# Per-tile layout of the transposed-embedding buffer `embT`, with its own zero pad per tile, and the `hot_moved` counts that follow it

A Trainium2 kernel in raw Bass, reviewed for correctness before it was run.

## The reference

~~~python
import numpy as np
import jax
import jax.numpy as jnp
def _softmax(x, axis=-1):
    return jax.nn.softmax(x, axis=axis)
def _gelu(x):
    return jax.nn.gelu(x, approximate=True)
def _silu(x):
    return jax.nn.silu(x)
def _sigmoid(x):
    return jax.nn.sigmoid(x)
def _layernorm(x, axis=-1, eps=1e-05):
    m = jnp.mean(x, axis=axis, keepdims=True)
    v = jnp.var(x, axis=axis, keepdims=True)
    return (x - m) / jnp.sqrt(v + eps)
def _scatter_add(tgt, idx, src, axis=0):
    return tgt.at[idx].add(src)
def _segment_sum(src, seg, n):
    return jax.ops.segment_sum(src, seg, n)
kernel_name = 'mk_dlrm_tower_d1_rec_r8_f6bb90'
def setup_inputs(seed: int=0):
    np.random.seed(seed)
    _w = jnp.asarray
    def _rec_inputs():
        import jax
        import jax.numpy as jnp
        _tk = jax.random.key(seed)
        ids = jnp.stack([jax.random.randint(jax.random.fold_in(_tk, 200 + f), (2048,), 0, v, jnp.int32) for f, v in enumerate([1000, 12500, 1000, 125000, 1250, 1000, 1000, 12500, 1000, 1000, 1250, 12500, 1000, 12500, 1000, 1250, 1000, 1000, 1250, 1000, 1000, 1000, 12500, 1000, 1250, 1000])], axis=1)
        tbl_0 = 0.05 * jax.random.normal(jax.random.fold_in(_tk, 500 + 0), (1000, 128), jnp.float32)
        tbl_1 = 0.05 * jax.random.normal(jax.random.fold_in(_tk, 500 + 1), (12500, 128), jnp.float32)
        tbl_2 = 0.05 * jax.random.normal(jax.random.fold_in(_tk, 500 + 2), (1000, 128), jnp.float32)
        tbl_3 = 0.05 * jax.random.normal(jax.random.fold_in(_tk, 500 + 3), (125000, 128), jnp.float32)
        tbl_4 = 0.05 * jax.random.normal(jax.random.fold_in(_tk, 500 + 4), (1250, 128), jnp.float32)
        tbl_5 = 0.05 * jax.random.normal(jax.random.fold_in(_tk, 500 + 5), (1000, 128), jnp.float32)
        tbl_6 = 0.05 * jax.random.normal(jax.random.fold_in(_tk, 500 + 6), (1000, 128), jnp.float32)
        tbl_7 = 0.05 * jax.random.normal(jax.random.fold_in(_tk, 500 + 7), (12500, 128), jnp.float32)
        tbl_8 = 0.05 * jax.random.normal(jax.random.fold_in(_tk, 500 + 8), (1000, 128), jnp.float32)
        tbl_9 = 0.05 * jax.random.normal(jax.random.fold_in(_tk, 500 + 9), (1000, 128), jnp.float32)
        tbl_10 = 0.05 * jax.random.normal(jax.random.fold_in(_tk, 500 + 10), (1250, 128), jnp.float32)
        tbl_11 = 0.05 * jax.random.normal(jax.random.fold_in(_tk, 500 + 11), (12500, 128), jnp.float32)
        tbl_12 = 0.05 * jax.random.normal(jax.random.fold_in(_tk, 500 + 12), (1000, 128), jnp.float32)
        tbl_13 = 0.05 * jax.random.normal(jax.random.fold_in(_tk, 500 + 13), (12500, 128), jnp.float32)
        tbl_14 = 0.05 * jax.random.normal(jax.random.fold_in(_tk, 500 + 14), (1000, 128), jnp.float32)
        tbl_15 = 0.05 * jax.random.normal(jax.random.fold_in(_tk, 500 + 15), (1250, 128), jnp.float32)
        tbl_16 = 0.05 * jax.random.normal(jax.random.fold_in(_tk, 500 + 16), (1000, 128), jnp.float32)
        tbl_17 = 0.05 * jax.random.normal(jax.random.fold_in(_tk, 500 + 17), (1000, 128), jnp.float32)
        tbl_18 = 0.05 * jax.random.normal(jax.random.fold_in(_tk, 500 + 18), (1250, 128), jnp.float32)
        tbl_19 = 0.05 * jax.random.normal(jax.random.fold_in(_tk, 500 + 19), (1000, 128), jnp.float32)
        tbl_20 = 0.05 * jax.random.normal(jax.random.fold_in(_tk, 500 + 20), (1000, 128), jnp.float32)
        tbl_21 = 0.05 * jax.random.normal(jax.random.fold_in(_tk, 500 + 21), (1000, 128), jnp.float32)
        tbl_22 = 0.05 * jax.random.normal(jax.random.fold_in(_tk, 500 + 22), (12500, 128), jnp.float32)
        tbl_23 = 0.05 * jax.random.normal(jax.random.fold_in(_tk, 500 + 23), (1000, 128), jnp.float32)
        tbl_24 = 0.05 * jax.random.normal(jax.random.fold_in(_tk, 500 + 24), (1250, 128), jnp.float32)
        tbl_25 = 0.05 * jax.random.normal(jax.random.fold_in(_tk, 500 + 25), (1000, 128), jnp.float32)
        _rk = jax.random.fold_in(_tk, 7)
        r_dense_output = -0.000520686 + 1.00062 * jax.random.normal(jax.random.fold_in(_rk, 101), (2048, 128), jnp.float32)
        W_top1 = 0.0405887 * jax.random.normal(jax.random.fold_in(_tk, 801), (607, 512), jnp.float32)
        W_top2 = 0.0441942 * jax.random.normal(jax.random.fold_in(_tk, 802), (512, 256), jnp.float32)
        W_top3 = 0.0625 * jax.random.normal(jax.random.fold_in(_tk, 803), (256, 1), jnp.float32)
        b_top1 = jnp.zeros((512,), jnp.float32)
        b_top2 = jnp.zeros((256,), jnp.float32)
        return (r_dense_output, ids, tbl_0, tbl_1, tbl_2, tbl_3, tbl_4, tbl_5, tbl_6, tbl_7, tbl_8, tbl_9, tbl_10, tbl_11, tbl_12, tbl_13, tbl_14, tbl_15, tbl_16, tbl_17, tbl_18, tbl_19, tbl_20, tbl_21, tbl_22, tbl_23, tbl_24, tbl_25, W_top1, b_top1, W_top2, b_top2, W_top3)
    r_dense_output, ids, tbl_0, tbl_1, tbl_2, tbl_3, tbl_4, tbl_5, tbl_6, tbl_7, tbl_8, tbl_9, tbl_10, tbl_11, tbl_12, tbl_13, tbl_14, tbl_15, tbl_16, tbl_17, tbl_18, tbl_19, tbl_20, tbl_21, tbl_22, tbl_23, tbl_24, tbl_25, W_top1, b_top1, W_top2, b_top2, W_top3 = _rec_inputs()
    def _L0_rec_setup():
        import jax, jax.numpy as jnp
        import numpy as np
        B, NUM_SPARSE, D = (2048, 26, 128)
        key = jax.random.key(seed)
        k1, k2 = jax.random.split(key)
        dense_output = jax.random.normal(k1, (B, D), dtype=jnp.float32)
        embeddings = jax.random.normal(k2, (B, NUM_SPARSE, D), dtype=jnp.float32)
        return {'dense_output': dense_output, 'embeddings': embeddings}
    _L0_rec_all = _L0_rec_setup()
    _L0_rec_in = {k: v for k, v in _L0_rec_all.items() if k in ()}
    del _L0_rec_all
    return {'r_dense_output': r_dense_output, 'ids': ids, 'tbl_0': tbl_0, 'tbl_1': tbl_1, 'tbl_2': tbl_2, 'tbl_3': tbl_3, 'tbl_4': tbl_4, 'tbl_5': tbl_5, 'tbl_6': tbl_6, 'tbl_7': tbl_7, 'tbl_8': tbl_8, 'tbl_9': tbl_9, 'tbl_10': tbl_10, 'tbl_11': tbl_11, 'tbl_12': tbl_12, 'tbl_13': tbl_13, 'tbl_14': tbl_14, 'tbl_15': tbl_15, 'tbl_16': tbl_16, 'tbl_17': tbl_17, 'tbl_18': tbl_18, 'tbl_19': tbl_19, 'tbl_20': tbl_20, 'tbl_21': tbl_21, 'tbl_22': tbl_22, 'tbl_23': tbl_23, 'tbl_24': tbl_24, 'tbl_25': tbl_25, 'W_top1': W_top1, 'b_top1': b_top1, 'W_top2': W_top2, 'b_top2': b_top2, 'W_top3': W_top3}
def reference(r_dense_output, ids, tbl_0, tbl_1, tbl_2, tbl_3, tbl_4, tbl_5, tbl_6, tbl_7, tbl_8, tbl_9, tbl_10, tbl_11, tbl_12, tbl_13, tbl_14, tbl_15, tbl_16, tbl_17, tbl_18, tbl_19, tbl_20, tbl_21, tbl_22, tbl_23, tbl_24, tbl_25, W_top1, b_top1, W_top2, b_top2, W_top3):
    import jax
    import jax.numpy as jnp
    def _L0_rec_ref(dense_output, embeddings):
        import jax, jax.numpy as jnp
        import numpy as np
        B, NUM_SPARSE, D = (2048, 26, 128)
        combined = jnp.concatenate([dense_output[:, None, :], embeddings], axis=1)
        interactions = jnp.einsum('bfd,bgd->bfg', combined, combined)
        F = combined.shape[1]
        iu, ju = jnp.triu_indices(F, k=1)
        interactions_flat = interactions[:, iu, ju]
        return jnp.concatenate([dense_output, interactions_flat], axis=1)
    e = jnp.stack([tbl_0[ids[:, 0]], tbl_1[ids[:, 1]], tbl_2[ids[:, 2]], tbl_3[ids[:, 3]], tbl_4[ids[:, 4]], tbl_5[ids[:, 5]], tbl_6[ids[:, 6]], tbl_7[ids[:, 7]], tbl_8[ids[:, 8]], tbl_9[ids[:, 9]], tbl_10[ids[:, 10]], tbl_11[ids[:, 11]], tbl_12[ids[:, 12]], tbl_13[ids[:, 13]], tbl_14[ids[:, 14]], tbl_15[ids[:, 15]], tbl_16[ids[:, 16]], tbl_17[ids[:, 17]], tbl_18[ids[:, 18]], tbl_19[ids[:, 19]], tbl_20[ids[:, 20]], tbl_21[ids[:, 21]], tbl_22[ids[:, 22]], tbl_23[ids[:, 23]], tbl_24[ids[:, 24]], tbl_25[ids[:, 25]]], axis=1)
    z = _L0_rec_ref(r_dense_output, e)
    z = z.reshape(z.shape[0], -1)
    h = jnp.concatenate([z, r_dense_output], axis=1)
    h = jnp.maximum(h @ W_top1 + b_top1, 0.0)
    h = jnp.maximum(h @ W_top2 + b_top2, 0.0)
    y = h @ W_top3
    return y
_drawn_inputs = setup_inputs
def setup_inputs(seed=0):
    import zlib
    import numpy as np
    out = dict(_drawn_inputs(seed))
    spreads = {'b_top1': (0.0, 0.1), 'b_top2': (0.0, 0.1)}
    factors = {}
    for name, (base, spread) in spreads.items():
        noise = np.random.default_rng([zlib.crc32(name.encode()), seed]).standard_normal(out[name].shape)
        drawn = base * np.exp(spread * noise) if base else spread * noise
        out[name] = jnp.asarray(drawn.astype(out[name].dtype))
    for name, factor in factors.items():
        out[name] = (out[name] * factor).astype(out[name].dtype)
    return out
~~~

## The kernel before

This version read memory that it had not written, or went out of bounds:

~~~text
RuntimeError: Attempt to read data for sbuf tensor embT (id: 10) accessed memory that's partially uninitialized
~~~

~~~python
import concourse.bass as bass
from concourse import mybir
from contextlib import ExitStack
TILE, TILES, QUADS = 128, 2, 4
ONE_HOT = 6
def dlrm_tower_kernel(nc, dense, ids, ids_hot, tables, tables_hot, w_top1, b_top1, w_top2, b_top2, w_top3, out):
    fp32 = mybir.dt.float32
    fp32r = mybir.dt.float32r
    i32 = mybir.dt.int32
    ALU = mybir.AluOpType
    ACT = mybir.ActivationFunctionType
    P = 128
    D = dense.shape[1]
    B = dense.shape[0]
    NX = len(tables_hot)
    NGV = len(tables) + 1
    F = NGV + NX
    J, Q = QUADS, 32
    N = P * TILES
    R = TILES * Q
    U = B // N
    GROUPS = [range(g, min(g + 4, NGV)) for g in range(0, NGV, 4)]
    NG = len(GROUPS)
    QB = 16
    NP = F * (F - 1) // 2
    ZC = 3
    ZP = NP // ZC
    OFF = [f * (F - 1) - f * (f - 1) // 2 for f in range(F)]
    H1, H2 = w_top1.shape[1], w_top2.shape[1]
    M1, M2 = H1 // P, H2 // P
    V = tables_hot[0].shape[0]
    VC = 8
    VP = V // VC
    ORDER = [("T", 0), ("O", 0), ("V", 0), ("O", 1), ("Z", 0), ("G", (0, 0)), ("O", 2), ("L1", 0),
             ("G", (0, 1)), ("T", 1), ("L1", 1), ("O", 3), ("G", (1, 0)), ("L2", 0), ("O", 4),
             ("G", (1, 1)), ("L2", 1), ("O", 5), ("L3", 0)]
    assert NX % 2 == 0 and NX == 6 and TILES * NG % 2 == 0 and NP % ZC == 0 and V == VC * VP
    assert M1 == 4 and M2 == 2 and U * N == B and U > 3
    VB = 4
    VF = [range(f, min(f + 2 * VB, F - 1)) for f in range(0, F - 1, 2 * VB)]
    assert F % 2 == 1
    V0, Z0 = 0, len(VF)
    L10 = Z0 + ZC
    L20 = L10 + 2
    L30 = L20 + 2
    NB = L30 + 1
    assert NB % 2 == 0
    ctx = ExitStack()
    with ctx:
        def sb_(name, shape, dt=fp32):
            return ctx.enter_context(nc.sbuf_tensor(name, shape, dt))
        def sem(name):
            return ctx.enter_context(nc.semaphore(name))
        idx = [sb_(f"idx{s}", [P, NGV - 1], i32) for s in range(2)]
        emb = [sb_(f"emb{s}", [P, NGV, D]) for s in range(2)]
        embT = sb_("embT", [P, N * F + 32 - F])
        hotT = sb_("hotT", [P, NX, N])
        idx_hot = sb_("idx_hot", [P, NX, N], i32)
        row_i = sb_("row_i", [P, VC], i32)
        row = sb_("row", [P, VC])
        hot = [sb_(f"hot{s}", [VP, VC, N], fp32r) for s in range(2)]
        tab_hi = sb_("tab_hi", [VP, NX, VC, D], fp32r)
        tab_lo = sb_("tab_lo", [VP, NX, VC, D], fp32r)
        stage = [sb_(f"stage{s}", [P, VC * D]) for s in range(2)]
        denseT = sb_("denseT", [P, J, R])
        dense_hi = sb_("dense_hi", [P, N], fp32r)
        dense_lo = sb_("dense_lo", [P, N], fp32r)
        gram = sb_("gram", [P, F, R])
        pairs = sb_("pairs", [R, J, NP])
        pairs_hi = sb_("pairs_hi", [ZP, ZC, N], fp32r)
        pairs_lo = sb_("pairs_lo", [ZP, ZC, N], fp32r)
        h1 = sb_("h1", [P, M1, N])
        h1_hi = sb_("h1_hi", [P, M1, N], fp32r)
        h1_lo = sb_("h1_lo", [P, M1, N], fp32r)
        h2 = sb_("h2", [P, M2, N])
        y = sb_("y", [1, N])
        wz_hi = sb_("wz_hi", [ZP, ZC, H1], fp32r)
        wz_lo = sb_("wz_lo", [ZP, ZC, H1], fp32r)
        wd = sb_("wd", [P, H1])
        wd_hi = sb_("wd_hi", [P, H1], fp32r)
        wd_lo = sb_("wd_lo", [P, H1], fp32r)
        w2_hi = sb_("w2_hi", [P, M1, H2], fp32r)
        w2_lo = sb_("w2_lo", [P, M1, H2], fp32r)
        w3 = sb_("w3", [P, M2])
        b1 = sb_("b1", [P, M1])
        b2 = sb_("b2", [P, M2])
        ident = sb_("ident", [P, P])
        def bank(name):
            return ctx.enter_context(nc.psum_tensor(name, [P, 512], fp32))
        tp = [bank(f"tp{i}") for i in range(2)]
        op = bank("op")
        ip = bank("ip")
        gp = [bank(f"gp{i}") for i in range(2)]
        wp = [bank(f"wp{i}") for i in range(2)]
        s_ident = sem("s_ident")
        s_zero = sem("s_zero")
        s_pad = sem("s_pad")
        s_rowi = sem("s_rowi")
        s_row = sem("s_row")
        s_stage = [sem(f"s_stage{s}") for s in range(2)]
        s_hi = sem("s_hi")
        s_lo = sem("s_lo")
        s_wd = sem("s_wd")
        s_small = sem("s_small")
        s_idx = [sem(f"s_idx{s}") for s in range(2)]
        s_dense = [sem(f"s_dense{s}") for s in range(2)]
        s_emb = [[sem(f"s_emb{s}_{g}") for g in range(NG)] for s in range(2)]
        s_idx_hot = sem("s_idx_hot")
        ip_full = sem("ip_full")
        hot_made = sem("hot_made")
        op_full = sem("op_full")
        op_free = sem("op_free")
        hot_moved = sem("hot_moved")
        tp_full = [sem(f"tp_full{b}") for b in range(2)]
        tp_free = [sem(f"tp_free{b}") for b in range(2)]
        gp_full = [sem(f"gp_full{b}") for b in range(2)]
        gp_free = [sem(f"gp_free{b}") for b in range(2)]
        wp_full = [sem(f"wp_full{b}") for b in range(2)]
        wp_free = [sem(f"wp_free{b}") for b in range(2)]
        dense_hi_done = sem("dense_hi_done")
        h1_half = sem("h1_half")
        dense_cut = sem("dense_cut")
        pairs_cut = sem("pairs_cut")
        h1_cut = sem("h1_cut")
        h1_done = sem("h1_done")
        s_out = sem("s_out")
        TU = TILES * NG // 2
        GU = TILES
        WU = NB // 2
        def wait(eng, semaphore, value):
            if not isinstance(value, int) or value > 0:
                eng.wait_ge(semaphore, value)
        def units(eng, unit):
            unit(0)
            with eng.Fori(1, U - 2) as u:
                unit(u)
            unit(U - 2)
            unit(U - 1)
        def before(u, a):
            return not isinstance(u, int) or 0 <= u + a < U
        STAGED = NX + 3
        block = ctx.enter_context(nc.Block())
        @block.sync
        def _(sp):
            def load_tile(u, t):
                at = u * N + t * P
                sp.dma_start(idx[t][:, :], ids[bass.ds(at, P), :]).then_inc(s_idx[t], 16)
                sp.dma_start(emb[t][:, 0, :], dense[bass.ds(at, P), :]).then_inc(s_dense[t], 16)
            def load_idx_hot(v):
                sp.dma_start(idx_hot[:, :, :], ids_hot[bass.ds(v, 1), :].to_broadcast([P, NX * N])
                             .rearrange("p (x n) -> p x n", n=N)).then_inc(s_idx_hot, 16)
            load_tile(0, 0)
            load_idx_hot(0)
            load_tile(0, 1)
            for k in range(STAGED):
                s = k % 2
                if k >= 2:
                    sp.wait_ge(s_lo, k - 1)
                if k < NX:
                    sp.dma_start(stage[s][0:VP, :], tables_hot[k].rearrange("(p c) d -> p (c d)", c=VC)).then_inc(s_stage[s], 16)
                elif k == NX:
                    sp.dma_start(stage[s][0:ZP, :], w_top1[D:D + 2 * ZP, :].rearrange("(c p) n -> p c n", p=ZP)
                                 ).then_inc(s_stage[s], 16)
                elif k == NX + 1:
                    sp.dma_start(stage[s][0:ZP, 0:H1], w_top1[D + 2 * ZP:D + NP, :]).then_inc(s_stage[s], 16)
                else:
                    sp.dma_start(stage[s][:, :], w_top2.rearrange("(k p) n -> p k n", p=P)).then_inc(s_stage[s], 16)
            sp.wait_ge(s_lo, STAGED - 1)
            s = STAGED % 2
            sp.dma_start(stage[s][:, 0:H1], w_top1[0:D, :]).then_inc(s_stage[s], 16)
            sp.dma_start(stage[s][:, H1:2 * H1], w_top1[D + NP:, :]).then_inc(s_stage[s], 16)
            sp.dma_start(w3[:, :], w_top3).then_inc(s_small, 16)
            sp.dma_start(b1[:, :], b_top1).then_inc(s_small, 16)
            sp.dma_start(b2[:, :], b_top2).then_inc(s_small, 16)
            sp.wait_ge(hot_made, NX)
            load_idx_hot(1)
            def unit(u):
                if before(u, 1):
                    for t in range(TILES):
                        for b in range(2):
                            sp.wait_ge(tp_full[b], u * TU + ((t + 1) * NG + 1 - b) // 2)
                        load_tile(u + 1, t)
                if before(u, 2):
                    sp.wait_ge(ip_full, (u + 1) * NX)
                    load_idx_hot(u + 2)
            units(sp, unit)
        @block.gpsimd
        def _(pool):
            nc.gpsimd.memset(ident[:, :], 0.0).then_inc(s_zero, 1)
            nc.gpsimd.iota(row_i[:, :], [[1, VC]], base=0, channel_multiplier=VC).then_inc(s_rowi, 1)
            nc.gpsimd.memset(embT[:, N * F:], 0.0).then_inc(s_pad, 1)
            pool.wait_ge(s_zero, 1)
            nc.gpsimd.affine_select(out=ident[:, :], in_=ident[:, :], compare_op=ALU.not_equal, fill=1.0,
                                    base=0, pattern=[[-1, P]], channel_multiplier=1).then_inc(s_ident, 1)
            pool.wait_ge(s_rowi, 1)
            nc.gpsimd.tensor_copy(row[:, :], row_i[:, :]).then_inc(s_row, 1)
            turned = [pool.alloc_register(f"turned{b}") for b in range(2)]
            for b in range(2):
                pool.reg_mov(turned[b], 1)
            def unit(u):
                for t in range(TILES):
                    pool.wait_ge(s_idx[t], u * 16 + 16)
                    for g, vectors in enumerate(GROUPS):
                        b = (t * NG + g) % 2
                        if isinstance(u, int):
                            wait(pool, tp_full[b], (u - 1) * TU + (t * NG + g) // 2 + 1 if u else 0)
                        else:
                            pool.wait_ge(tp_full[b], turned[b])
                            pool.reg_add(turned[b], turned[b], 1)
                        for f in vectors:
                            if f:
                                nc.gpsimd.indirect_dma_start(
                                    emb[t][:, f, :], None, tables[f - 1],
                                    bass.IndirectOffsetOnAxis(ap=idx[t][:, f - 1:f], axis=0),
                                ).then_inc(s_emb[t][g], 16)
            units(pool, unit)
        def part(k):
            s = stage[k % 2]
            if k < NX:
                return s[0:VP, :], tab_hi[:, k, :, :], tab_lo[:, k, :, :]
            if k == NX:
                return s[0:ZP, :], wz_hi[:, 0:2, :], wz_lo[:, 0:2, :]
            if k == NX + 1:
                return s[0:ZP, 0:H1], wz_hi[:, 2, :], wz_lo[:, 2, :]
            if k == NX + 2:
                return s[:, :], w2_hi[:, :, :], w2_lo[:, :, :]
            return wd[:, :], wd_hi[:, :], wd_lo[:, :]
        def flat(ap):
            return ap if len(ap.shape) == 2 else ap.rearrange("p a b -> p (a b)")
        def embT_of(f, n, at, size):
            return embT[:, 0:N * F].rearrange("p (b f) -> p f b", f=F)[:, f:f + n, at:at + size]
        def copy_pairs(copy, b, vectors):
            for i, f in enumerate(vectors):
                lot = slice(i % 2 * R, i % 2 * R + R)
                last = copy(pairs[:, :, OFF[f]:OFF[f] + F - 1 - f],
                            wp[b][lot, i // 2 * P:(i // 2 + 1) * P].rearrange("p (j f) -> p j f", f=32)[:, :, f + 1:F])
            return last
        @block.vector
        def _(dve):
            def make_hot(v, k):
                n = v * NX + k
                wait(dve, op_full, n - 1)
                if isinstance(v, int) and v == 0:
                    indices = idx_hot[0:VP, k, :]
                else:
                    dve.wait_ge(ip_full, n - NX + 1)
                    indices = ip[0:VP, 0:N]
                for c in range(VC):
                    last = nc.vector.tensor_scalar(hot[k % 2][:, c, :], indices, row[0:VP, c:c + 1], None, ALU.is_equal)
                last.then_inc(hot_made, 1)
            def cut(k):
                src, hi, lo = part(k)
                dve.wait_ge(s_hi, k + 1)
                nc.vector.tensor_tensor(flat(lo), flat(src), flat(hi).bitcast(fp32), ALU.subtract).then_inc(s_lo, 1)
            dve.wait_ge(s_row, 1)
            dve.wait_ge(s_idx_hot, 16)
            for k in range(NX):
                make_hot(0, k)
                cut(k)
            for k in range(NX, STAGED):
                cut(k)
            dve.wait_ge(s_stage[STAGED % 2], 16 * (STAGED // 2 + 2))
            s = stage[STAGED % 2]
            nc.vector.tensor_tensor(wd[:, :], s[:, 0:H1], s[:, H1:2 * H1], ALU.add).then_inc(s_wd, 1)
            cut(STAGED)
            make_hot(1, 0)
            make_hot(1, 1)
            def unit(u):
                dve.wait_ge(op_free, (u + 1) * NX)
                if before(u, -1):
                    dve.wait_ge(gp_full[1], u * GU)
                nc.vector.tensor_copy(embT_of(NGV, NX, 0, N), hotT[:, :, :]).then_inc(hot_moved, 1)
                if before(u, -1):
                    cut_dense(u - 1)
                for step, a in ORDER:
                    if step == "O" and before(u, 1):
                        if a + 2 < NX:
                            make_hot(u + 1, a + 2)
                        elif before(u, 2):
                            make_hot(u + 2, a + 2 - NX)
                    elif before(u, -1):
                        tower(u - 1, step, a)
            def cut_dense(u):
                for b in range(2):
                    dve.wait_ge(tp_free[b], (u + 1) * TU)
                src = denseT[:, :, :].rearrange("p j r -> p (j r)")
                nc.vector.tensor_copy(dense_hi[:, :], src).then_inc(dense_hi_done, 1)
                dve.wait_ge(dense_hi_done, u + 1)
                nc.vector.tensor_tensor(dense_lo[:, :], src, dense_hi[:, :].bitcast(fp32), ALU.subtract).then_inc(dense_cut, 1)
            def tower(u, step, a):
                if step == "V":
                    for i, vectors in enumerate(VF):
                        if (V0 + i) % 2 == 0:
                            dve.wait_ge(wp_full[0], u * WU + (V0 + i) // 2 + 1)
                            copy_pairs(nc.vector.tensor_copy, 0, vectors).then_inc(wp_free[0], 1)
                elif step == "Z":
                    for c in range(ZC):
                        b = (Z0 + c) % 2
                        dve.wait_ge(pairs_cut, u * ZC + c + 1)
                        nc.vector.tensor_tensor(pairs_lo[:, c, :], wp[b][0:ZP, 0:N], pairs_hi[:, c, :].bitcast(fp32),
                                                ALU.subtract).then_inc(wp_free[b], 1)
                elif step == "L1":
                    dve.wait_ge(h1_cut, u * 2 + a + 1)
                    half = slice(2 * a, 2 * a + 2)
                    nc.vector.tensor_tensor(flat(h1_lo[:, half, :]), flat(h1[:, half, :]),
                                            flat(h1_hi[:, half, :]).bitcast(fp32), ALU.subtract).then_inc(h1_done, 1)
            units(dve, unit)
            for step, a in ORDER:
                if step in ("V", "Z", "L1"):
                    if step == "V":
                        cut_dense(U - 1)
                    tower(U - 1, step, a)
        @block.scalar
        def _(act):
            def copy(dst, src):
                return nc.scalar.activation(dst, src, ACT.Copy)
            def indices(v, k):
                n = v * NX + k
                act.wait_ge(hot_made, n)
                if k == 0:
                    act.wait_ge(s_idx_hot, v * 16 + 16)
                copy(ip[0:VP, 0:N], idx_hot[0:VP, k, :]).then_inc(ip_full, 1)
            def cut(k):
                src, hi, _ = part(k)
                if k < STAGED:
                    act.wait_ge(s_stage[k % 2], 16 * (k // 2 + 1))
                else:
                    act.wait_ge(s_wd, 1)
                copy(flat(hi), src).then_inc(s_hi, 1)
            def looked_up(v, k):
                n = v * NX + k
                act.wait_ge(op_full, n + 1)
                copy(hotT[:, k, :], op[:, 0:N]).then_inc(op_free, 1)
            for k in range(NX):
                cut(k)
                if k:
                    looked_up(0, k - 1)
            looked_up(0, NX - 1)
            for k in range(NX, STAGED + 1):
                cut(k)
            indices(1, 0)
            indices(1, 1)
            act.wait_ge(s_small, 48)
            def unit(u):
                if before(u, -1):
                    act.wait_ge(hot_moved, u + 1)
                    act.wait_ge(dense_cut, u)
                else:
                    act.wait_ge(hot_moved, 1)
                for step, a in ORDER:
                    if step == "T":
                        for g, vectors in enumerate(GROUPS):
                            n = a * NG + g
                            b = n % 2
                            act.wait_ge(tp_full[b], u * TU + n // 2 + 1)
                            if g == 0:
                                copy(denseT[:, :, a * Q:(a + 1) * Q],
                                     tp[b][:, 0:P].rearrange("p (j q) -> p j q", q=Q))
                            copy(embT_of(vectors[0], len(vectors), a * P, P),
                                 tp[b][:, 0:len(vectors) * P].rearrange("p (f b) -> p f b", b=P)
                                 ).then_inc(tp_free[b], 1)
                    elif step == "G":
                        t, b = a
                        act.wait_ge(gp_full[b], u * GU + t + 1)
                        at = t * Q + b * QB
                        copy(gram[:, :, at:at + QB].rearrange("p f r -> p r f"),
                             gp[b][:, 0:QB * F].rearrange("p (q f) -> p q f", f=F)).then_inc(gp_free[b], 1)
                    elif step == "O":
                        if before(u, 1):
                            looked_up(u + 1, a)
                            if a + 2 < NX:
                                indices(u + 1, a + 2)
                            elif before(u, 2):
                                indices(u + 2, a + 2 - NX)
                    elif before(u, -1):
                        tower(u - 1, step, a)
            def tower(u, step, a):
                if step == "V":
                    for i, vectors in enumerate(VF):
                        if (V0 + i) % 2 == 1:
                            act.wait_ge(wp_full[1], u * WU + (V0 + i) // 2 + 1)
                            copy_pairs(copy, 1, vectors).then_inc(wp_free[1], 1)
                elif step == "Z":
                    for c in range(ZC):
                        n = Z0 + c
                        act.wait_ge(wp_full[n % 2], u * WU + n // 2 + 1)
                        copy(pairs_hi[:, c, :], wp[n % 2][0:ZP, 0:N]).then_inc(pairs_cut, 1)
                elif step == "L1":
                    n = L10 + a
                    act.wait_ge(wp_full[n % 2], u * WU + n // 2 + 1)
                    for i in range(2):
                        m = 2 * a + i
                        last = nc.scalar.activation(h1[:, m, :], wp[n % 2][:, i * N:(i + 1) * N], ACT.Relu, bias=b1[:, m:m + 1])
                        last.then_inc([h1_half, wp_free[n % 2]][i], 1)
                    act.wait_ge(h1_half, u * 2 + a + 1)
                    act.wait_ge(wp_free[n % 2], u * WU + n // 2 + 1)
                    half = slice(2 * a, 2 * a + 2)
                    copy(flat(h1_hi[:, half, :]), flat(h1[:, half, :])).then_inc(h1_cut, 1)
                elif step == "L2":
                    n = L20 + a
                    act.wait_ge(wp_full[n % 2], u * WU + n // 2 + 1)
                    nc.scalar.activation(h2[:, a, :], wp[n % 2][:, 0:N], ACT.Relu, bias=b2[:, a:a + 1]).then_inc(wp_free[n % 2], 1)
                elif step == "L3":
                    n = L30
                    act.wait_ge(wp_full[n % 2], u * WU + n // 2 + 1)
                    wait(act, s_out, u * 16)
                    copy(y[:, :], wp[n % 2][0:1, 0:N]).then_inc(wp_free[n % 2], 1)
                    act.wait_ge(wp_free[n % 2], u * WU + n // 2 + 1)
                    act.dma_start(out[bass.ds(u * N, N), :].rearrange("n o -> o n"), y[:, :]).then_inc(s_out, 16)
            units(act, unit)
            for step, a in ORDER:
                if step in ("V", "Z", "L1", "L2", "L3"):
                    tower(U - 1, step, a)
            act.wait_ge(s_out, U * 16)
        @block.tensor
        def _(pe):
            def look_up(v, k):
                n = v * NX + k
                pe.wait_ge(hot_made, n + 1)
                wait(pe, op_free, n)
                if isinstance(v, int) and v == 0:
                    pe.wait_ge(s_lo, k + 1)
                for c in range(VC):
                    for part_of in (tab_hi, tab_lo):
                        last = nc.tensor.matmul(op[:, 0:N], part_of[:, k, c, :], hot[k % 2][:, c, :],
                                                start=(c == 0 and part_of is tab_hi),
                                                stop=(c == VC - 1 and part_of is tab_lo))
                last.then_inc(op_full, 1)
            def products(o, terms):
                all_ = [m for w_hi, w_lo, x_hi, x_lo in terms for m in ((w_hi, x_hi), (w_hi, x_lo), (w_lo, x_hi))]
                for i, (w, x) in enumerate(all_):
                    last = nc.tensor.matmul(o, w, x, start=(i == 0), stop=(i == len(all_) - 1))
                return last
            for k in range(NX):
                look_up(0, k)
            pe.wait_ge(s_ident, 1)
            pe.wait_ge(s_pad, 1)
            def unit(u):
                for step, a in ORDER:
                    if step == "T":
                        for g, vectors in enumerate(GROUPS):
                            n = a * NG + g
                            b = n % 2
                            if g == 0:
                                pe.wait_ge(s_dense[a], u * 16 + 16)
                            rows = 16 * len([f for f in vectors if f])
                            pe.wait_ge(s_emb[a][g], u * rows + rows)
                            wait(pe, tp_free[b], u * TU + n // 2)
                            for i, f in enumerate(vectors):
                                last = nc.tensor.transpose(tp[b][:, i * P:(i + 1) * P], emb[a][:, f, :], ident[:, :])
                            last.then_inc(tp_full[b], 1)
                    elif step == "G":
                        t, b = a
                        if b == 0:
                            for i in range(2):
                                pe.wait_ge(tp_free[i], u * TU + ((t + 1) * NG + 1 - i) // 2)
                            pe.wait_ge(hot_moved, u + 1)
                        wait(pe, gp_free[b], u * GU + t)
                        for j in range(J):
                            for q in range(QB):
                                at = (t * P + j * Q + b * QB + q) * F
                                last = nc.tensor.matmul(gp[b][32 * j:32 * j + 32, q * F:(q + 1) * F],
                                                        embT[:, at:at + 32], embT[:, at:at + F],
                                                        start=True, stop=True)
                        last.then_inc(gp_full[b], 1)
                    elif step == "O":
                        if before(u, 1):
                            look_up(u + 1, a)
                    elif before(u, -1):
                        tower(u - 1, step, a)
            turned = pe.alloc_register("turned")
            pe.reg_mov(turned, Z0 // 2)
            def tower(u, step, a):
                if step == "V":
                    for b in range(2):
                        pe.wait_ge(gp_free[b], (u + 1) * GU)
                    for i, vectors in enumerate(VF):
                        b = (V0 + i) % 2
                        wait(pe, wp_free[b], u * WU + (V0 + i) // 2)
                        for k, f in enumerate(vectors[::2]):
                            last = nc.tensor.transpose(wp[b][:, k * P:(k + 1) * P],
                                                       gram[:, f:f + 2, :].rearrange("p f r -> p (f r)"), ident[:, :])
                        last.then_inc(wp_full[b], 1)
                elif step == "Z":
                    pe.wait_ge(wp_free[1], u * WU + Z0 // 2)
                    for c in range(ZC):
                        b = (Z0 + c) % 2
                        if b == 0:
                            value = (Z0 + c) // 2
                            if isinstance(u, int):
                                pe.wait_ge(wp_free[0], u * WU + value)
                            else:
                                pe.wait_ge(wp_free[0], turned)
                                pe.reg_add(turned, turned, 1 if c == 0 else WU - 1)
                        for j in range(J):
                            last = nc.tensor.transpose(wp[b][0:ZP, j * R:(j + 1) * R],
                                                       pairs[:, j, c * ZP:(c + 1) * ZP], ident[0:R, 0:R])
                        last.then_inc(wp_full[b], 1)
                elif step == "L1":
                    n = L10 + a
                    if a == 0:
                        pe.wait_ge(s_lo, STAGED + 1)
                        for b in range(2):
                            pe.wait_ge(wp_free[b], u * WU + (L10 + 1 - b) // 2)
                        pe.wait_ge(dense_cut, u + 1)
                    wait(pe, wp_free[n % 2], u * WU + n // 2)
                    for i in range(2):
                        cols = slice((2 * a + i) * P, (2 * a + i + 1) * P)
                        last = products(wp[n % 2][:, i * N:(i + 1) * N],
                                        [(wd_hi[:, cols], wd_lo[:, cols], dense_hi[:, :], dense_lo[:, :])]
                                        + [(wz_hi[:, c, cols], wz_lo[:, c, cols], pairs_hi[:, c, :], pairs_lo[:, c, :])
                                           for c in range(ZC)])
                    last.then_inc(wp_full[n % 2], 1)
                elif step == "L2":
                    n = L20 + a
                    pe.wait_ge(h1_done, u * 2 + 2)
                    wait(pe, wp_free[n % 2], u * WU + n // 2)
                    cols = slice(a * P, (a + 1) * P)
                    products(wp[n % 2][:, 0:N], [(w2_hi[:, k, cols], w2_lo[:, k, cols], h1_hi[:, k, :], h1_lo[:, k, :])
                                                 for k in range(M1)]).then_inc(wp_full[n % 2], 1)
                elif step == "L3":
                    n = L30
                    for b in range(2):
                        pe.wait_ge(wp_free[b], u * WU + (L30 + 1 - b) // 2)
                    for k in range(M2):
                        last = nc.tensor.matmul(wp[n % 2][0:1, 0:N], w3[:, k:k + 1], h2[:, k, :],
                                                start=(k == 0), stop=(k == M2 - 1))
                    last.then_inc(wp_full[n % 2], 1)
            units(pe, unit)
            for step, a in ORDER:
                if step in ("V", "Z", "L1", "L2", "L3"):
                    tower(U - 1, step, a)
def in_tiles(a):
    q = TILE // QUADS
    a = a.reshape(a.shape[0] // (TILE * TILES), QUADS, TILES, q, a.shape[1])
    return a.transpose(0, 2, 1, 3, 4).reshape(-1, a.shape[4])
def kernel(**inputs):
    import numpy as np
    import concourse.bacc as bacc
    from concourse.bass_utils import run_bass_kernel_spmd
    nc = bacc.Bacc("TRN2", target_bir_lowering=False, num_devices=1)
    arrays = {}
    def feed(name, a):
        a = np.ascontiguousarray(a)
        arrays[f"in_{name}"] = a
        return nc.dram_tensor(f"in_{name}", a.shape, mybir.dt.from_np(a.dtype), kind="ExternalInput").ap()
    n_tables = inputs["ids"].shape[1]
    by_size = sorted(range(n_tables), key=lambda i: inputs[f"tbl_{i}"].shape[0])
    one_hot = sorted(by_size[:ONE_HOT])
    gathered = [i for i in range(n_tables) if i not in one_hot]
    order = [0] + [i + 1 for i in gathered + one_hot]
    n_vectors, width = n_tables + 1, inputs["r_dense_output"].shape[1]
    row_of, row = {}, width
    for f in range(n_vectors):
        for g in range(f + 1, n_vectors):
            row_of[f, g] = row
            row += 1
    pair_rows = [row_of[min(order[a], order[b]), max(order[a], order[b])]
                 for a in range(n_vectors) for b in range(a + 1, n_vectors)]
    w_top1 = np.asarray(inputs["W_top1"])
    w_top1 = w_top1[list(range(width)) + pair_rows + list(range(row, w_top1.shape[0]))]
    ids_rows = in_tiles(np.asarray(inputs["ids"]))
    unit = TILE * TILES
    ids_hot = ids_rows[:, one_hot].reshape(-1, unit, ONE_HOT).transpose(0, 2, 1).reshape(-1, ONE_HOT * unit)
    by_partition = [np.asarray(inputs[n]).reshape(-1, TILE).T for n in ("b_top1", "b_top2", "W_top3")]
    dense = feed("dense", in_tiles(np.asarray(inputs["r_dense_output"])))
    ids = feed("ids", ids_rows[:, gathered])
    hot = feed("ids_hot", ids_hot)
    tables = [feed(f"tbl_{i}", np.asarray(inputs[f"tbl_{i}"])) for i in gathered]
    tables_hot = [feed(f"tbl_{i}", np.asarray(inputs[f"tbl_{i}"])) for i in one_hot]
    w1 = feed("W_top1", w_top1)
    w2 = feed("W_top2", np.asarray(inputs["W_top2"]))
    b1, b2, w3 = (feed(n, a) for n, a in zip(("b_top1", "b_top2", "W_top3"), by_partition))
    out = nc.dram_tensor("out_y", (dense.shape[0], 1), mybir.dt.float32, kind="ExternalOutput").ap()
    dlrm_tower_kernel(nc, dense, ids, hot, tables, tables_hot, w1, b1, w2, b2, w3, out)
    r = run_bass_kernel_spmd(nc, [arrays], core_ids=[0])
    return r.results[0]["out_y"]
~~~

## The change

The Gram step multiplies 32 columns of `embT` per sample so that each matmul fills a whole 32-partition quadrant of PSUM, five columns more than the 27 features. The buffer is now split into one section per tile, each ending in five zeroed columns, so a tile's last sample reads its own pad and does not depend on the next tile. The copy of the looked-up vectors is made per tile, and `hot_moved` counts two per unit. The tensor engine can then wait for only the tile it is about to use.

~~~diff
--- before.py
+++ after.py
@@ -52,9 +52,9 @@
         def sem(name):
             return ctx.enter_context(nc.semaphore(name))
         idx = [sb_(f"idx{s}", [P, NGV - 1], i32) for s in range(2)]
         emb = [sb_(f"emb{s}", [P, NGV, D]) for s in range(2)]
-        embT = sb_("embT", [P, N * F + 32 - F])
+        embT = sb_("embT", [P, TILES, P * F + 32 - F])
         hotT = sb_("hotT", [P, NX, N])
         idx_hot = sb_("idx_hot", [P, NX, N], i32)
         row_i = sb_("row_i", [P, VC], i32)
         row = sb_("row", [P, VC])
@@ -187,9 +187,9 @@
         @block.gpsimd
         def _(pool):
             nc.gpsimd.memset(ident[:, :], 0.0).then_inc(s_zero, 1)
             nc.gpsimd.iota(row_i[:, :], [[1, VC]], base=0, channel_multiplier=VC).then_inc(s_rowi, 1)
-            nc.gpsimd.memset(embT[:, N * F:], 0.0).then_inc(s_pad, 1)
+            nc.gpsimd.memset(embT[:, :, P * F:], 0.0).then_inc(s_pad, 1)
             pool.wait_ge(s_zero, 1)
             nc.gpsimd.affine_select(out=ident[:, :], in_=ident[:, :], compare_op=ALU.not_equal, fill=1.0,
                                     base=0, pattern=[[-1, P]], channel_multiplier=1).then_inc(s_ident, 1)
             pool.wait_ge(s_rowi, 1)
@@ -226,10 +226,10 @@
                 return s[:, :], w2_hi[:, :, :], w2_lo[:, :, :]
             return wd[:, :], wd_hi[:, :], wd_lo[:, :]
         def flat(ap):
             return ap if len(ap.shape) == 2 else ap.rearrange("p a b -> p (a b)")
-        def embT_of(f, n, at, size):
-            return embT[:, 0:N * F].rearrange("p (b f) -> p f b", f=F)[:, f:f + n, at:at + size]
+        def embT_of(f, n, t):
+            return embT[:, t, 0:P * F].rearrange("p (b f) -> p f b", f=F)[:, f:f + n, :]
         def copy_pairs(copy, b, vectors):
             for i, f in enumerate(vectors):
                 lot = slice(i % 2 * R, i % 2 * R + R)
                 last = copy(pairs[:, :, OFF[f]:OFF[f] + F - 1 - f],
@@ -268,9 +268,10 @@
             def unit(u):
                 dve.wait_ge(op_free, (u + 1) * NX)
                 if before(u, -1):
                     dve.wait_ge(gp_full[1], u * GU)
-                nc.vector.tensor_copy(embT_of(NGV, NX, 0, N), hotT[:, :, :]).then_inc(hot_moved, 1)
+                for t in range(TILES):
+                    nc.vector.tensor_copy(embT_of(NGV, NX, t), hotT[:, :, t * P:(t + 1) * P]).then_inc(hot_moved, 1)
                 if before(u, -1):
                     cut_dense(u - 1)
                 for step, a in ORDER:
                     if step == "O" and before(u, 1):
@@ -342,12 +343,12 @@
             indices(1, 1)
             act.wait_ge(s_small, 48)
             def unit(u):
                 if before(u, -1):
-                    act.wait_ge(hot_moved, u + 1)
+                    act.wait_ge(hot_moved, (u + 1) * TILES)
                     act.wait_ge(dense_cut, u)
                 else:
-                    act.wait_ge(hot_moved, 1)
+                    act.wait_ge(hot_moved, TILES)
                 for step, a in ORDER:
                     if step == "T":
                         for g, vectors in enumerate(GROUPS):
                             n = a * NG + g
@@ -355,9 +356,9 @@
                             act.wait_ge(tp_full[b], u * TU + n // 2 + 1)
                             if g == 0:
                                 copy(denseT[:, :, a * Q:(a + 1) * Q],
                                      tp[b][:, 0:P].rearrange("p (j q) -> p j q", q=Q))
-                            copy(embT_of(vectors[0], len(vectors), a * P, P),
+                            copy(embT_of(vectors[0], len(vectors), a),
                                  tp[b][:, 0:len(vectors) * P].rearrange("p (f b) -> p f b", b=P)
                                  ).then_inc(tp_free[b], 1)
                     elif step == "G":
                         t, b = a
@@ -453,15 +454,15 @@
                         t, b = a
                         if b == 0:
                             for i in range(2):
                                 pe.wait_ge(tp_free[i], u * TU + ((t + 1) * NG + 1 - i) // 2)
-                            pe.wait_ge(hot_moved, u + 1)
+                            pe.wait_ge(hot_moved, u * TILES + t + 1)
                         wait(pe, gp_free[b], u * GU + t)
                         for j in range(J):
                             for q in range(QB):
-                                at = (t * P + j * Q + b * QB + q) * F
+                                at = (j * Q + b * QB + q) * F
                                 last = nc.tensor.matmul(gp[b][32 * j:32 * j + 32, q * F:(q + 1) * F],
-                                                        embT[:, at:at + 32], embT[:, at:at + F],
+                                                        embT[:, t, at:at + 32], embT[:, t, at:at + F],
                                                         start=True, stop=True)
                         last.then_inc(gp_full[b], 1)
                     elif step == "O":
                         if before(u, 1):
~~~

## The check

The check is the build for the chip, then a run in the instruction-level simulator with its race detector on. The run must end, and the outputs must be finite and agree with the reference within bounds. The ways it can end:

A. it passes
B. a data race: two accesses to the same memory (SBUF, PSUM or DRAM) that nothing orders, a PSUM bank conflict among them
C. a semaphore race: a wait that different increments can meet, or an increment or clear that is not ordered with a wait and can change what the wait sees
D. deadlock or hang: instructions wait on each other for ever, whether the build finds the cycle, the simulator stops, or the run times out
E. NaN or inf turns up in an output or on the way
F. wrong values: finite, but they differ from the reference by more than the check allows
G. a read of memory that was never written or still holds another tile's data, or an access out of bounds
H. the build refuses the kernel: no space, an operand or instruction that the hardware rules do not allow, or a check of the builder such as low-precision accumulation
I. the chip stops the program with an error

## The review, before the run

Sizes: F=27, NGV=21, NX=6, N=256, U=8, NG=6, TU=6, WU=6, GU=2.

**Bounds and initialisation of `embT`.** A section has 128·27+5 = 3461 columns. The largest start is `at = (96+16+15)*27` = 3429, and 3429+32 = 3461, so the read ends exactly at the section end. In the old layout the same read at t=0 entered sample 0 of tile 1, which `("T", 1)` writes only after `("G", (0, 1))`. That was the uninitialised read.
- Pad: `memset(embT[:, :, P * F:], 0.0)` covers both sections. PE waits on `s_pad` before the units, and nothing rewrites the pad.
- Features 0–20: PE waits `tp_free[i]` at 6u+3 for t=0 and 6u+6 for t=1. These are the exact counts of ACT's copies.
- Features 21–26: PE waits `u * TILES + t + 1`. DVE issues tile 0, then tile 1, in order, so the count names the right copy.

**Reuse of `embT`.** DVE waits `gp_full[1], u * GU`, meaning every G of earlier units. PE finishes in order, so the `gp[0]` reads are covered. ACT rewrites features only after `hot_moved` reaches `(u + 1) * TILES`, which follows that DVE wait. ACT writing tile 1 no longer touches bytes read by G of tile 0.

**Reuse of `hotT`.** ACT overwrites it at the O steps. It first waits for both copies, 2(u+1), or `TILES` in unit 0. A leftover `u + 1` here would have been a race; both branches were changed.

**Indices.** `hotT[:, :, t * P:(t + 1) * P]` is [128,6,128] and matches `embT_of(NGV, NX, t)`. Columns are t·128+j·32+q on both sides. `gram` uses r = t·32+b·16+q, and the tower's column j·64+r is the original row order undone by `in_tiles`.

**PSUM.** `gp[b]` uses 16·27 = 432 columns. All four quadrants get 32 rows, so ACT's full-partition read is initialised. Rows 27–31 are finite products with the next sample or zeros, and `copy_pairs` drops them with `f + 1:F`. Each Gram matmul both starts and stops its group. Per the Trainium skill's PSUM page, a start clears flags rather than data, so neighbouring columns survive.

**Later code the old run never reached.**
- `wp` order is V 0–3, Z 4–6, L1 7–8, L2 9–10, L3 11, six uses per bank. Z waits 2 on each bank and 3 for c=2. L1 waits 4 and 3. L3 waits 6 and 5. All agree with the increments.
- PE's `turned` runs 2, 3, 8, 9, …, which equals 6u'+2 and 6u'+3 for tower unit u'.
- `dense_hi` in the tail: the last `cut_dense` follows DVE's wait on `h1_cut` of the previous tower, so L1's reads are over.
- `h1`, `h1_hi` and `pairs` are rewritten only after a later PE result that follows their readers.
- `idx` and `emb` reloads wait on `tp_full`. Gathers wait on the same group of the previous unit.

**Deadlock.** DVE at the start of unit u needs O5 and G(1,1) of unit u−1. ACT needs DVE's two copies. PE's T0 needs tp banks freed in unit u−1. Within a unit, the chain from `make_hot` through `look_up` and `looked_up` to `indices` follows ORDER on all engines. No cycle was found.

**Build.** `embT` grows by 20 bytes to a total near 195 KiB per partition, under the roughly 208 KiB usable. PSUM stays at eight banks. The new wait values 2u+1 and 2u+2 replace u+1 on PE, so register use barely moves.

**Numerics.** The arithmetic is unchanged: fp32 Gram and split hi/lo products.

**Least trusted place.** The `hot_moved` rescaling across DVE, ACT and PE deserves the least trust. All three waits were updated consistently. The residual risk is the tower code that the earlier run stopped short of.

Chances: A 83%, B 4%, C 2%, D 2%, E 1%, F 3%, G 2%, H 3%, I 0%.
Forecast: A

## The result

The version passed the check.

## Why

**The earlier run decides the main point.** It stopped with "Attempt to read data for sbuf tensor embT (id: 10) accessed memory that's partially uninitialized". In the old layout the last sample of tile 0 started at column 127·27 = 3429 and read 32 columns, 3429 to 3460. Columns 3456 to 3460 were features 0 to 4 of tile 1's first sample. In `ORDER`, `("G", (0, 1))` stands before `("T", 1)`, so in unit 0 nothing had written them. The message names the tensor and not the instruction, so the place is counted out from the code. It is the one such read found, and the change that removes it passes.

**Bounds and pad.** `embT = sb_("embT", [P, TILES, P * F + 32 - F])` gives each section 3461 columns, and the last read ends at 3461. `memset(embT[:, :, P * F:], 0.0)` writes both pads, and `pe.wait_ge(s_pad, 1)` orders them before the first Gram. Clearing only the last section's pad would leave the same unwritten read at tile 0 (not run). Keeping `t * P` in `at` beside the new index `t` would put every tile 1 read at or past column 3456 (not run).

**The extra rows.** Each sample writes 32 partitions of its quadrant, so ACT's read of `gp[b][:, 0:QB * F]` finds every partition written. Rows 27 to 31 mix in the next sample or the zeros. They never reach the result, because `copy_pairs` takes `[:, :, f + 1:F]`.

**Features 0 to 20.** PE waits for `tp_free[i]` at 6u+3 for tile 0 and 6u+6 for tile 1, which are exactly ACT's copies so far. ACT's next rewrite waits for `tp_full` of the next unit's transposes, and PE issues those after the last Gram.

**Features 21 to 26.** DVE copies tile 0 and then tile 1, and each adds one to `hot_moved`. PE's `u * TILES + t + 1` names the right copy. ACT waits for both copies before its T copies, so PE's `tp_free` wait already implies the `hot_moved` wait. DVE's rewrite in unit u follows `dve.wait_ge(gp_full[1], u * GU)`, which covers every earlier Gram.

**`hotT` in unit 0 is the tightest spot.** ACT overwrites `hotT[:, 0, :]` at `("O", 0)`. The one-hot block that lookup uses is made in DVE's preamble, before the copies, so `op_full` does not order the overwrite after them. Only `act.wait_ge(hot_moved, TILES)` does. Had it stayed at 1, ACT could have overwritten columns that DVE's second copy was still reading, which is a data race (not run).

**`hotT` in later units.** There `act.wait_ge(hot_moved, (u + 1) * TILES)` has a second guard. DVE's u-th `dense_cut` increment comes from `cut_dense(u - 1)`, issued after both copies of unit u, and ACT waits for `dense_cut` to reach u.

**What the evidence does not settle.** No run left out a wait, so which ones are needed is argued from the code. The pass shows that the tower code, `turned` registers included, meets the check, but does not test each count alone.

## On a chip

The pass shows neither timing nor a chip run. The Gram packs sixteen started groups into one bank per quadrant and reads them together, which rests on a start clearing flags and not data; the Trainium skill's page "PSUM — Partial Sum Buffer" reports that as measured on trn2. The code also lets one increment on the last DVE instruction stand for earlier ones, as in `last.then_inc(hot_made, 1)`; the check accepted this, and no chip run is shown.

## The review in hindsight

The forecast was right. The deciding steps were 3429+32 = 3461 for the section bound, the two-section memset, and checking that all `hot_moved` waits on ACT and PE were rescaled.

One step was too strong. The review wrote "A leftover `u + 1` here would have been a race" without separating ACT's two branches. For u ≥ 1, `u + 1` would indeed already be met by earlier units, but the next line, `act.wait_ge(dense_cut, u)`, still orders ACT after unit u's copies. DVE issues `cut_dense(u - 1)` after them, and the code elsewhere lets a later increment on an engine cover earlier instructions. The wait with no second guard is `act.wait_ge(hot_moved, TILES)` in the else branch, for unit 0.

The review also missed that PE's `hot_moved` wait is implied by its `tp_free` wait, so waiting for one tile cannot let Gram start earlier while ACT waits for both. Neither point affects the result.

## What to carry to other kernels

When an operand is widened past its data to fill a hardware unit, find the columns that the last item of every tile reads, and ask what has written them by that step of the first trip. A pad at the end of the whole buffer does not serve tiles that are used before their neighbour is filled. When one increment becomes several, rescale every wait on that semaphore, the first-trip branch included, and find out for each whether another wait already covers it.
